# A change to a kernel

A Trainium2 kernel in raw Bass. Each change is traced through the code before it is run; then its result is given, and at the end why.

## The inputs

The reference program's inputs, by name, type and shape:

~~~text
x: float32 [4, 128, 512]
ctx_512: float32 [4, 2048, 256]
L0_xattn_Wq: float32 [512, 512]
L0_xattn_bq: float32 [512]
L0_xattn_Wk: float32 [256, 512]
L0_xattn_bk: float32 [512]
L0_xattn_Wv: float32 [256, 512]
L0_xattn_bv: float32 [512]
L0_attn_D: float32 [512]
L0_attn_Lambda_re: float32 [64]
L0_attn_Lambda_im: float32 [64]
L0_attn_log_dt: float32 [512]
L0_attn_W_re: float32 [512, 64]
L0_attn_W_im: float32 [512, 64]
L0_ffn_w_gate: float32 [512, 8]
L0_ffn_b_gate: float32 [8]
L0_ffn_W1: float32 [8, 512, 2048]
L0_ffn_b1: float32 [8, 2048]
L0_ffn_W2: float32 [8, 2048, 512]
L0_ffn_b2: float32 [8, 512]
~~~

## The kernel

This version passes the check below. Parts that the changes do not touch are left out, as marked.

~~~python
from contextlib import ExitStack
import concourse.bass as bass
from concourse import mybir
F32 = mybir.dt.float32
I32 = mybir.dt.int32
U32 = mybir.dt.uint32
ALU = mybir.AluOpType
ACT = mybir.ActivationFunctionType
AX = mybir.AxisListType.X
P = 128
NB, LQ, D = 4, 128, 512
LK, DC = 2048, 256
NS = 64
NE, DM = 8, 2048
DCH, CCH, MCH = D // P, DC // P, DM // P
KCH = LK // P
# ... lines 17 to 22 stand in the diff
NB2 = 4
NSLOT = 10
UNITS = 4
EPS = 1e-5
ROUND = 1.5 * 2.0 ** 23
TWO_PI = 6.283185307179586
TABLES = {}
# ... lines 30 to 40 stand in the diff
FILLS = [(S_BANK[d], ("wqk", d)) for d in range(DCH)] + [(O_BANK, ("bias",))]
# ... lines 42 to 78 stand in the diff
for _bank, _what in FILLS:
# ... lines 80 to 86 stand in the diff
    with ExitStack() as stack:
        def sb(name, shape, dt=F32):
            return stack.enter_context(nc.sbuf_tensor(name, shape, dt))
        def sem(name):
            return stack.enter_context(nc.semaphore(name))
        bank = stack.enter_context(nc.psum_tensor("bank", [P, 8, 512], F32))
        ring = sb("ring", [P, NSLOT, 4096])
        x_sb = sb("x_sb", [P, NB, D])
# ... lines 95 to 98 left out
        wri = late[:, 2 * D:4 * D].rearrange("p (k h) -> p k h", k=2)
        dt_sb = late[:, 4 * D:5 * D]
# ... lines 101 to 105 left out
        def table(name):
            lo, hi = TABLES[name]
            return tab[:, lo:hi]
        ident, ones = table("ident"), table("ones")
        ctx_sb = [ring[:, b, :].rearrange("p (k c) -> p k c", k=KCH) for b in range(NB)]
        a_sin = ring[:, 2:4, :].rearrange("p s (a h) -> p (s a) h", h=D)
        a_tab = ring[:, 6:8, :].rearrange("p s (a h) -> p (s a) h", h=D)
        b_tab = ring[:, 4, :].rearrange("p (b h) -> p b h", h=D)
        b_sin1 = ring[:, 5, :].rearrange("p (b h) -> p b h", h=D)
        k_parts = ring[:, 5, :].rearrange("p (b h) -> p b h", h=D)
        b_sin2 = work[:].rearrange("p (b h) -> p b h", h=D)
# ... lines 117 to 124 left out
        ctx_t = scratch[:, 4096:6144].rearrange("p (u c n) -> p u c n", u=2, c=CCH)
# ... lines 126 to 128 left out
        bv_sb = kfreq[:, 0, :]
# ... lines 130 to 133 left out
        round_v = hbuf[:].rearrange("p (a h) -> p a h", h=D)
        wv_sb = hbuf[:].rearrange("p (c n) -> p c n", c=CCH)
        hid_t = hbuf[:].rearrange("p (y m s) -> p y m s", y=2, m=HB_CH)
        round_g = small[:].rearrange("p (a h) -> p a h", h=D)
        k_time = small[:, 0:D]
# ... lines 139 to 141 left out
        b2_sb = [work[:, i * D:(i + 1) * D] for i in range(NB2)]
        hid, x_win_2d, y_raw = [work[:, 2048 + i * D:2560 + i * D] for i in range(2)], work[:, 3072:3584], work[:, 3584:4096]
        x_win = x_win_2d.rearrange("p (c n) -> p c n", c=DCH)
        y_tok = xn2
        _next = [0]
        def col(n):
# ... lines 148 to 154 stand in the diff
        bkq_sb = col(2 * DCH).rearrange("p (e k) -> p e k", k=2)
        bkq_prod, bkq_sum = col(DCH), col(1)
        qbias, wqb, q_bk = col(3), col(DCH), col(NB)
        qmax, rsum, nbias = col(NB * NQ), col(NB * NQ), col(NB)
        rmax, rmax_q, rtot = col(1), col(1), col(1)
# ... lines 160 to 180 left out
        win_i = icols[:, 0:NE + 1]
        off_i = icols[:, 9:17]
# ... lines 183 to 186 left out
        filled = [sem(f"bank{k}_filled") for k in range(8)]
        drained = [sem(f"bank{k}_drained") for k in range(8)]
        place_loaded = [sem(f"place{k}_loaded") for k in range(NSLOT)]
        params_loaded, tab_loaded, x_loaded = sem("params_loaded"), sem("tab_loaded"), sem("x_loaded")
        qk_loaded, bv_loaded, wri_loaded = sem("qk_loaded"), sem("bv_loaded"), sem("wri_loaded")
        wv_loaded, gate_loaded, d_loaded = sem("wv_loaded"), sem("gate_loaded"), sem("d_loaded")
        bias_loaded = sem("bias_loaded")
        b2_loaded = [sem(f"b2_{i}_loaded") for i in range(NB2)]
        dve_step = sem("dve_step")
        pool_step = sem("pool_step")
# ... lines 197 to 203 stand in the diff
        u_ready, spec_ready, xn2_ready = sem("u_ready"), sem("spec_ready"), sem("xn2_ready")
        hot_ready, lsub_ready, lexp_ready = sem("hot_ready"), sem("lsub_ready"), sem("lexp_ready")
        windows_ready, rows_ready = sem("windows_ready"), sem("rows_ready")
        onehot_ready, pad_ready, xw_ready = sem("onehot_ready"), sem("pad_ready"), sem("xw_ready")
        h_filled = [sem(f"h{p}_filled") for p in range(2)]
        h_copied = [sem(f"h{p}_copied") for p in range(2)]
        t_filled = [sem(f"t{p}_filled") for p in range(2)]
        h_ready = [sem(f"h{p}_ready") for p in range(2)]
        o_done = [sem(f"o{p}_done") for p in range(2)]
        y_copied, y_added, rows_sent = sem("y_copied"), sem("y_added"), sem("rows_sent")
        gathered = [sem(f"gathered{b}") for b in range(NB)]
        result_ready, result_sent = sem("result_ready"), sem("result_sent")
# ... lines 216 to 219 left out
        def after_fill(eng, what):
            b, n = FILL_NO[what]
            eng.wait_ge(filled[b], n)
# ... lines 223 to 232 left out
        def may_read(eng, what):
            after_fill(eng, what)
            return bank[:, FILL_NO[what][0], :]
        def did_read(ins, what):
            ins.then_inc(drained[FILL_NO[what][0]], 1)
        def sorted_tokens(eng, c, copy):
            src = may_read(eng, ("xs", c))
            did_read(copy(xs_t[:, c, 0:NB * P], src), ("xs", c))
        def window_row(offset, i):
            return nc.s_assert_within(offset + i * P, 0, NB * P,
                                      skip_runtime_bounds_check_because="windows cover only the tokens there are")
        def hidden_may_copy(eng, parity, w, k):
            eng.wait_ge(h_filled[parity], 2 * w + k + 3)
            eng.wait_ge(t_filled[parity], 2 * w + k + 1)
# ... lines 247 to 261 stand in the diff
                if u < 2:
                    src = w1[e].rearrange("(d p) m -> p d m", p=P)[:, :, u * 1024:(u + 1) * 1024]
                    dst = place.rearrange("p (d m) -> p d m", d=DCH)
                else:
                    src = w2[e].rearrange("(m p) n -> p m n", p=P)[:, (u - 2) * 8:(u - 1) * 8, :]
                    dst = place.rearrange("p (m n) -> p m n", m=8)
                sp.dma_start(dst, src).then_inc(place_loaded[weight_place(j)], 16)
            for j in range(NSLOT):
                if j == 0:
                    after_fill(sp, ("k1", 7))
# ... lines 272 to 276 left out
            sp.wait_ge(windows_ready, 1)
            last = [sp.value_load(win_i[0:1, e + 1:e + 2], min_val=0, max_val=MAXW) for e in range(NE)]
            def load_b2(e):
                sp.dma_start(b2_sb[e % NB2], b2[e].partition_broadcast(P)).then_inc(b2_loaded[e % NB2], 16)
# ... lines 281 to 283 left out
            for j in range(NSLOT, NE * UNITS):
                e, u = divmod(j - NSLOT, UNITS)
                if u == 0 and 1 <= e <= NE - NB2:
                    sp.wait_ge(y_added, last[e - 1] + 1)
                    sp.wait_ge(b2_loaded[e - 1], 16)
                    load_b2(e - 1 + NB2)
                sp.wait_ge((h_filled if u < 2 else o_done)[1], 2 * last[e] + 1 + u % 2)
                sp.wait_ge(place_loaded[weight_place(j)], 16 * (weight_count(j) - 1))
                load_unit(j)
            for b in range(NB):
                sp.wait_ge(result_ready, b + 1)
# ... lines 295 to 313 stand in the diff
            act.wait_ge(step_mag_ready, 1)
            for i in range(AH + BL):
# ... lines 316 to 333 stand in the diff
                    if b > 0:
                        after_fill(act, ("pT", b - 1, j))
                    src = may_read(act, ("s", b, j))
                    did_read(act.activation(probs[:, j * 512:(j + 1) * 512], src, ACT.Exp,
                                            bias=nbias[:, b:b + 1], accum_out=rsum[:, NQ * b + j:NQ * b + j + 1]),
                             ("s", b, j))
            def turned_gate_rows(b):
                src = may_read(act, ("x2T", b))
# ... lines 342 to 347 stand in the diff
                    if j % 2:
                        src = may_read(act, ("pT", b, j))
                        if b > 0:
                            after_fill(act, ("pv", b - 1))
# ... lines 352 to 376 stand in the diff
                        for k in range(2):
                            hidden_may_copy(act, 0, w, k)
                            act.activation(hid[0], bank[:, H_BANK[0], :], ACT.Identity).then_inc(h_copied[0], 1)
# ... lines 380 to 388 left out
                        act.activation(y_raw, bank[:, Y_BANK, :], ACT.Identity).then_inc(y_copied, 1)
        @block.vector
        def _(dve):
            steps = [0]
            def link(ins):
                steps[0] += 1
# ... lines 395 to 405 stand in the diff
                for i, t in enumerate(tiles):
                    link(dve.bn_stats(bn6, x_sb[:, t, :]))
                    link(dve.bn_aggr(mv[:, 2 * i:2 * i + 2], bn6))
                var = mv.rearrange("p (t k) -> p t k", k=2)[:, 0:n, 1:2]
                dve.tensor_scalar(var_eps[:, 0:n].unsqueeze(2), var, EPS, None, ALU.add).then_inc(var_ready, 1)
                norms[0] += 1
                dve.wait_ge(rstd_ready, norms[0])
                for i, t in enumerate(tiles):
# ... lines 414 to 421 stand in the diff
            for d in range(DCH):
                src = may_read(dve, ("wqk", d))
                dve.tensor_copy(wqk[:, d, :], src[:, 0:DC])
                did_read(dve.tensor_copy(wqb[:, d:d + 1], src[:, DC:DC + 1]), ("wqk", d))
            src = may_read(dve, ("bias",))
            did_read(dve.tensor_copy(qbias, src[:, 0:3]), ("bias",))
            for b in range(NB):
# ... lines 429 to 450 stand in the diff
                    if j >= 2:
                        after_fill(dve, ("s", b, j - 2))
                    elif b > 0:
                        after_fill(dve, ("s", b - 1, j + 2))
                    did_read(dve.tensor_copy(ctx_t[:, j % 2, c, :], src), ("ct", b, j, c))
            def quarter_max(b, j):
                src = may_read(dve, ("s", b, j))
                return dve.tensor_reduce(qmax[:, NQ * b + j:NQ * b + j + 1], src, AX, ALU.max)
            def row_bias(b):
# ... lines 460 to 482 stand in the diff
                own = table("own").unsqueeze(1).unsqueeze(1).to_broadcast([P, 8, BL, HG])
                for g in range(8):
                    src = may_read(dve, ("k1", g)).rearrange("p (g b h) -> p g b h", g=8, b=BL)
                    if g == 0:
                        dve.wait_ge(b_tab_ready, 1)
# ... lines 488 to 494 stand in the diff
                for i in range(2):
                    src = may_read(dve, ("k3", i))
                    did_read(dve.tensor_copy(kfreq[:, i, :], src), ("k3", i))
            def attention_out(b):
                src = may_read(dve, ("pv", b))
# ... lines 500 to 510 stand in the diff
                if b == 0:
                    dve.wait_ge(wr_done, 1)
                layer_norm([b], [u_sb]).then_inc(u_ready, 1)
            def freq_reads(b):
                uc, us = may_read(dve, ("uc", b)), may_read(dve, ("us", b))
                kc, ks = kfreq[:, 0, :], kfreq[:, 1, :]
                dve.tensor_tensor(prod1, uc, ks, ALU.mult)
                did_read(dve.tensor_tensor(y_cos, uc, kc, ALU.mult), ("uc", b))
                dve.tensor_tensor(prod2, us, ks, ALU.mult)
                did_read(dve.tensor_tensor(y_sin, us, kc, ALU.mult), ("us", b))
                after_read(dve, ("us", b))
                dve.tensor_tensor(y_cos, y_cos, prod2, ALU.subtract)
                dve.tensor_tensor(y_sin, y_sin, prod1, ALU.add).then_inc(spec_ready, 1)
# ... lines 524 to 528 left out
            def gate_reads(b):
                dve.wait_ge(gate_loaded, 32)
                src = may_read(dve, ("lg", b))
                did_read(dve.tensor_tensor(logits[:, b, :], src[:, 0:NE], bg_sb[:], ALU.add), ("lg", b))
            for b in range(NB):
                for j in range(NQ):
                    if j % 2 == 0:
                        src = may_read(dve, ("pT", b, j))
                        if b > 0:
                            after_fill(dve, ("pv", b - 1))
# ... lines 539 to 563 stand in the diff
            time_reads(3)
            gate_reads(3)
            def per_e(v):
                return v.unsqueeze(2).to_broadcast([P, NB, NE])
            after_read(dve, ("lg", 3))
            link(dve.tensor_reduce(lmax, logits, AX, ALU.max))
            link(dve.tensor_tensor(first, logits, per_e(lmax), ALU.is_equal))
            link(dve.tensor_tensor(first, first, table("rank_e").unsqueeze(1).to_broadcast([P, NB, NE]), ALU.mult))
            link(dve.tensor_reduce(fmax, first, AX, ALU.max))
            dve.tensor_tensor(hot, first, per_e(fmax), ALU.is_equal).then_inc(hot_ready, 1)
            dve.tensor_tensor(lsub, logits, per_e(lmax), ALU.subtract).then_inc(lsub_ready, 1)
# ... lines 575 to 588 left out
            dve.tensor_tensor(onehot.rearrange("p b (k s) -> p b k s", k=NB),
                              table("iota").unsqueeze(1).unsqueeze(1).to_broadcast([P, NB, NB, P]),
                              slot_k.unsqueeze(3).to_broadcast([P, NB, NB, P]), ALU.is_equal).then_inc(onehot_ready, 1)
            link(dve.tensor_scalar(nwin, nwin, ROUND, None, ALU.add))
            link(dve.tensor_scalar(nwin, nwin, ROUND, None, ALU.subtract))
            link(dve.tensor_tensor(cum_prod, before, nwin.unsqueeze(1).to_broadcast([P, NE + 1, NE]), ALU.mult))
            link(dve.tensor_reduce(cum9, cum_prod, AX, ALU.add))
            dve.tensor_copy(win_i, cum9).then_inc(windows_ready, 1)
            dve.tensor_copy(off_i, off9[:, 0:NE]).then_inc(windows_ready, 1)
            dve.tensor_copy(row_i, slot).then_inc(rows_ready, 1)
            one_ahead = [*h_copied, *t_filled, *h_ready, y_copied, y_added]
            for i, s in enumerate(one_ahead + 2 * (h_filled + o_done)):
                dve.memset(spare[:, i:i + 1], 0.0).then_inc(s, 1)
            dve.wait_ge(lexp_ready, 1)
# ... lines 603 to 621 stand in the diff
                            dve.tensor_copy(hid[1], bank[:, H_BANK[1], :]).then_inc(h_copied[1], 1)
                            dve.wait_ge(t_filled[1], 2 * w + k + 2)
                            dve.wait_ge(o_done[1], 2 * w + k + 2)
                            for i in range(HB_CH):
                                m = HB_CH * (2 * k + 1) + i
                                ins = dve.tensor_scalar(hid_t[:, 1, i, :], bank[:, T_BANK[1], i * P:(i + 1) * P],
                                                        b1_sb[:, e, m:m + 1], 0.0, ALU.add, ALU.max)
                            ins.then_inc(h_ready[1], 1)
            for b in range(NB):
                dve.wait_ge(gathered[b], 16)
                dve.scalar_tensor_tensor(out=x_sb[:, b, :], in0=y_tok[:, b, :], scalar=prob[:, b:b + 1],
                                         in1=x_sb[:, b, :], op0=ALU.mult, op1=ALU.add).then_inc(result_ready, 1)
        @block.gpsimd
        def _(pool):
            steps = [0]
            def link(ins):
                steps[0] += 1
                ins.then_inc(pool_step, 1)
                pool.wait_ge(pool_step, steps[0])
# ... lines 641 to 662 stand in the diff
            pool.wait_ge(b_sin_ready, 2)
# ... lines 664 to 669 stand in the diff
            bounds = [pool.value_load(win_i[0:1, e:e + 1], min_val=0, max_val=MAXW) for e in range(NE + 1)]
            offsets = [pool.value_load(off_i[0:1, e:e + 1], min_val=0, max_val=NB * P) for e in range(NE)]
            for e in range(NE):
                pool.wait_ge(b2_loaded[e % NB2], 16 * (e // NB2 + 1))
                with pool.If(bounds[e] < bounds[e + 1]):
                    with pool.Fori(bounds[e], bounds[e + 1]) as w:
                        first_row = window_row(offsets[e], w - bounds[e])
                        pool.wait_ge(y_copied, w + 2)
                        pool.wait_ge(rows_sent, 16 * w + 16)
                        pool.tensor_tensor(y_out, y_raw, b2_sb[e % NB2], ALU.add).then_inc(y_added, 1)
                        pool.wait_ge(y_added, w + 2)
                        pool.dma_start(y_rows[bass.ds(first_row, P), :], y_out).then_inc(rows_sent, 16)
            pool.wait_ge(rows_sent, 16 * bounds[NE] + 16)
# ... lines 683 to 689 left out
        def _(pe):
            def col_slice(c):
                return slice(c * P, (c + 1) * P)
            pe.wait_ge(qk_loaded, 48)
# ... lines 694 to 706 left out
            pe.wait_ge(tab_loaded, 16)
            pe.wait_ge(bkq_ready, 1)
            did_fill(pe.matmul(dst[:, 2:3], ones, bkq_sum, start=True, stop=True), ("bias",))
            pe.wait_ge(xn1_ready, 1)
# ... lines 711 to 730 left out
            def turn_context(b, j):
                if j == 0:
                    pe.wait_ge(place_loaded[b], 16)
                for c in range(CCH):
                    dst = may_fill(pe, ("ct", b, j, c))
                    for k in range(KPQ):
                        ins = pe.transpose(dst[:, col_slice(k)], ctx_sb[b][:, KPQ * j + k, col_slice(c)], ident)
                    did_fill(ins, ("ct", b, j, c))
# ... lines 739 to 760 left out
            def kernel_products():
                pe.wait_ge(a_tab_ready, 1)
                pe.wait_ge(b_tab_ready, 1)
                a_cols = a_tab.rearrange("p a (h g) -> p (a h) g", h=HG)
                b_cols = b_tab.rearrange("p b (h g) -> p (b h) g", h=HG)
                for g in range(8):
                    dst = may_fill(pe, ("k1", g))
                    for i in range(8):
                        ins = pe.matmul(dst[:, i * BL * HG:(i + 1) * BL * HG], a_cols[:, :, 8 * g + i],
                                        b_cols[:, :, 8 * g + i], start=True, stop=True)
                    did_fill(ins, ("k1", g))
                dst = may_fill(pe, ("k2",))
                after_read(pe, ("k1", 6))
                after_read(pe, ("k1", 7))
                pick = table("pick")
                for i in range(BL):
                    ins = pe.matmul(dst, pick[:, BL - 1 - i:BL - 1 - i + P], k_parts[:, i, :],
                                    start=i == 0, stop=i == BL - 1)
                did_fill(ins, ("k2",))
                after_read(pe, ("k2",))
                for i in range(2):
                    dst = may_fill(pe, ("k3", i))
                    did_fill(pe.matmul(dst, table(("cos_f", "sin_f")[i]), k_time, start=True, stop=True), ("k3", i))
            def values(b):
# ... lines 785 to 790 left out
                pe.wait_ge(wv_loaded, 16)
# ... lines 792 to 800 left out
            def to_time(b):
# ... lines 802 to 804 left out
                did_fill(pe.matmul(dst, table("sin_t"), y_sin, start=False, stop=True), ("y", b))
            def gate(b):
                pe.wait_ge(xn2_ready, b + 1)
                dst = may_fill(pe, ("x2T", b))
                for c in range(DCH):
                    ins = pe.transpose(dst[:, col_slice(c)], xn2[:, b, col_slice(c)], ident)
                did_fill(ins, ("x2T", b))
                dst = may_fill(pe, ("lg", b))
                pe.wait_ge(gate_loaded, 32)
                after_read(pe, ("x2T", b))
# ... lines 815 to 841 stand in the diff
            to_time(3)
            gate(3)
            dst = may_fill(pe, ("route",))
            pe.wait_ge(hot_ready, 1)
            for b in range(NB):
                for s in range(b + 1):
                    pe.matmul(dst[:, b * NE:(b + 1) * NE], ones if s < b else table("earlier"), hot[:, s, :],
# ... lines 849 to 888 left out
            pe.wait_ge(windows_ready, 2)
            bounds = [pe.value_load(win_i[0:1, e:e + 1], min_val=0, max_val=MAXW) for e in range(NE + 1)]
# ... lines 891 to 907 left out
def shape_tables():
    import numpy as np
    t = np.zeros((P, TABLE_COLS), np.float32)
    def put(name, value):
        lo, hi = TABLES[name]
        t[:, lo:hi] = value
    p = np.arange(P)
    angle = np.pi * (((2 * p[None, :] + 1) * p[:, None]) % (4 * P)) / (2 * P)
    put("ident", np.eye(P))
    put("ones", 1.0)
    put("cos_f", np.cos(angle))
    put("sin_f", np.sin(angle))
    put("cos_t", np.cos(angle.T) / P)
    put("sin_t", np.sin(angle.T) / P)
    put("pick", np.arange(P + BL - 1)[None, :] == (BL * (p // HG) + BL - 1)[:, None])
    put("own", np.arange(HG)[None, :] == (p % HG)[:, None])
    put("earlier", p[:, None] < p[None, :])
    put("iota", np.arange(P))
# ... lines 926 to 934 stand in the diff
    from concourse.bass_utils import run_bass_kernel_spmd
    g = {k: np.asarray(v) for k, v in inputs.items()}
    nc = bacc.Bacc("TRN2", target_bir_lowering=False, num_devices=1)
    w_re_t, w_im_t = g["L0_attn_W_re"].T, g["L0_attn_W_im"].T
    lam = np.stack([g["L0_attn_Lambda_re"], g["L0_attn_Lambda_im"]], 1)
    arrays = {
        "x": g["x"].reshape(NB * LQ, D),
# ... lines 942 to 945 left out
        "wv": g["L0_xattn_Wv"],
        "bv": g["L0_xattn_bv"],
        "log_dt": g["L0_attn_log_dt"],
        "w_ri": np.stack([np.concatenate([w_re_t, w_re_t]), np.concatenate([w_im_t, w_im_t])]),
        "lam": np.concatenate([lam, lam]),
        "d_skip": g["L0_attn_D"].reshape(1, D),
        "w_gate": g["L0_ffn_w_gate"],
        "b_gate": g["L0_ffn_b_gate"],
        "w1": g["L0_ffn_W1"],
# ... lines 955 to 960 stand in the diff
    args = [nc.dram_tensor(k, v.shape, mybir.dt.from_np(v.dtype), kind="ExternalInput").ap()
            for k, v in arrays.items()]
    out = nc.dram_tensor("out", (NB * LQ, D), F32, kind="ExternalOutput").ap()
    perceiver_layer(nc, *args, out)
    r = run_bass_kernel_spmd(nc, [arrays], core_ids=[0])
    return r.results[0]["out"].reshape(NB, LQ, D)
~~~

## The check

Each version is built for the chip and then run in the instruction-level simulator with its race detector on. The run must end, and the outputs must be finite and agree with the reference within bounds. A version can fail by a data race, a semaphore race, a deadlock, NaN or inf, wrong values, a read of memory that it has not written, or a refusal by the build. The simulator fills memory that was never written with NaN and refuses most reads of bytes that still belong to an earlier tile. The race detector takes semaphore waits and drains, with what follows from them, as order. Queue order serves between TensorE's matmuls and transposes, except in the row-tile case below; on another engine it does not order a compute instruction's write after an earlier compute instruction's read, whatever the distance. It also counts as data races, when nothing orders them, two engines on one PSUM bank and 32-partition quadrant, reads included; two matmuls from different row tiles of one tiling mode into one bank and quadrant; and two Pool instructions in which different Q7 cores both read or both write the same 16 partitions, the cores being counted from each operand's start partition. A wait on an engine's compute instruction covers its earlier compute instructions. Most reads of SBUF or PSUM bytes last written under another tensor's name are refused, padding included.

## Change 1, to the kernel above

~~~diff
--- before.py
+++ after.py
@@ -17,6 +17,7 @@
 NQ = 4
 KPQ = KCH // NQ
 AH, BL = 16, 8
+B_POOL = 4
 HG = P // AH
 MAXW = NE + (NB * LQ - NE) // P
 HB_CH = 4
@@ -30,11 +31,11 @@
 _at = 0
 for _name, _n in (("ident", P), ("ones", P), ("cos_f", P), ("sin_f", P), ("cos_t", P), ("sin_t", P),
                   ("pick", P + BL - 1), ("own", HG), ("earlier", P), ("iota", P), ("blocks", NB), ("rank_e", NE),
-                  ("before_e", (NE + 1) * NE), ("steps", AH + BL), ("phase", 3)):
+                  ("before_e", (NE + 1) * NE)):
     TABLES[_name] = (_at, _at + _n)
     _at += _n
 TABLE_COLS = _at
-COLS = 144
+COLS = 171
 S_BANK = [0, 1, 2, 3]
 T0, T1, T2, O_BANK = 4, 5, 6, 7
 H_BANK, T_BANK, Y_BANK = (4, 5), (6, 7), 0
@@ -42,37 +43,43 @@
 FILLS += [((T0, T1, T2, T0)[b], ("xnT", b)) for b in range(NB)]
 FILLS += [(S_BANK[c], ("q", c)) for c in range(CCH)] + [(O_BANK, ("qb",))]
 def _context_fills(b, j):
-    return [(T0, ("ct", b, j, 0)), (T1, ("ct", b, j, 1)), (S_BANK[j], ("s", b, j))]
+    return [(T0, ("ct", b, j, 0)), (T1, ("ct", b, j, 1))]
+def _score_fills(b, j):
+    return (_context_fills(b, j + 1) if j + 1 < NQ else []) + [(S_BANK[j], ("s", b, j))]
 def _kernel_fills():
     out = [((T0, T1)[g % 2], ("k1", g)) for g in range(8)]
     return out + [(T2, ("k2",)), (T0, ("k3", 0)), (T1, ("k3", 1))]
 def _value_fills(b):
-    return [(T2, ("anT", b)), (T0, ("av", b))]
+    return [(S_BANK[0] if b == NB - 1 else T2, ("anT", b)), (T0, ("av", b))]
 def _freq_fills(b):
     return [(T1, ("uc", b)), (T2, ("us", b))]
 def _time_fills(b):
     return [(T0, ("y", b))]
 def _gate_fills(b):
-    return [(T1, ("x2T", b)), (T2, ("lg", b))]
+    return [(T1, ("x2T", b)), (T2, ("lg", b))] if b == 0 else [(S_BANK[1], ("x2T", b)), (S_BANK[2], ("lg", b))]
+FILLS += _context_fills(0, 0)
 for _j in range(NQ):
-    FILLS += _context_fills(0, _j)
+    FILLS += _score_fills(0, _j)
+FILLS += _context_fills(1, 0)
 for _b in range(NB):
     for _j in range(NQ):
         FILLS.append((T2, ("pT", _b, _j)))
         if _b + 1 < NB:
-            FILLS += _context_fills(_b + 1, _j)
-    if _b == 1:
-        FILLS += _kernel_fills()
+            FILLS += _score_fills(_b + 1, _j)
+    if _b + 2 < NB:
+        FILLS += _context_fills(_b + 2, 0)
     if _b >= 1:
         FILLS += _value_fills(_b - 1)
     if _b >= 2:
         FILLS += _time_fills(_b - 2)
     FILLS.append((O_BANK, ("pv", _b)))
+    if _b == 1:
+        FILLS += _kernel_fills()
     if _b >= 1:
         FILLS += _freq_fills(_b - 1)
-    if _b >= 2:
-        FILLS += _gate_fills(_b - 2)
-FILLS += (_value_fills(3) + _time_fills(2) + _freq_fills(3) + _gate_fills(2) + _time_fills(3)
+    if _b == 2:
+        FILLS += _gate_fills(0)
+FILLS += (_value_fills(3) + _gate_fills(1) + _time_fills(2) + _freq_fills(3) + _gate_fills(2) + _time_fills(3)
           + _gate_fills(3) + [(T0, ("route",))] + [(S_BANK[c], ("xs", c)) for c in range(DCH)])
 FILL_NO = {}
 FILL_COUNT = [0] * 8
@@ -80,7 +87,7 @@
     FILL_COUNT[_bank] += 1
     FILL_NO[_what] = (_bank, FILL_COUNT[_bank])
 def perceiver_layer(nc, x, ctx, wq_t, wk_t, bkq, wv, bv, log_dt, w_ri, lam, d_skip,
-                    w_gate, b_gate, w1, b1, w2, b2, tables, out):
+                    w_gate, b_gate, w1, b1, w2, b2, times, tables, out):
     x_rows = x.rearrange("(b t) h -> t b h", t=P)
     out_rows = out.rearrange("(b t) h -> t b h", t=P)
     y_rows = nc.dram_tensor("y_rows", ((NB + 1) * P, D), F32, kind="Internal").ap()
@@ -148,7 +155,8 @@
             _next[0] += n
             assert _next[0] <= COLS
             return cols[:, _next[0] - n:_next[0]]
-        lam_c, decay = col(2), col(1)
+        lam_c, decay, times_c = col(2), col(1), col(AH + BL + 3)
+        step_l, phase_c = times_c[:, 0:AH + BL], times_c[:, AH + BL:]
         step_mag, step_ph = col(AH + BL), col(AH + BL)
         bn6, mv = col(6), col(2 * NB)
         rstd, var_eps, m_half = col(NB), col(NB), col(NB)
@@ -197,7 +205,9 @@
         dt_ready, step_mag_ready, step_ph_ready = sem("dt_ready"), sem("step_mag_ready"), sem("step_ph_ready")
         half_ready, zeros_ready, mags_ready = sem("half_ready"), sem("zeros_ready"), sem("mags_ready")
         a_phase_ready, b_phase_ready = sem("a_phase_ready"), sem("b_phase_ready")
-        a_sin_ready, b_sin_ready, wr_done = sem("a_sin_ready"), sem("b_sin_ready"), sem("wr_done")
+        b_phase_end_ready = sem("b_phase_end_ready")
+        a_sin_ready, b_sin_ready = sem("a_sin_ready"), sem("b_sin_ready")
+        wr_done, wi_done = sem("wr_done"), sem("wi_done")
         a_tab_ready, b_tab_ready = sem("a_tab_ready"), sem("b_tab_ready")
         var_ready, rstd_ready = sem("var_ready"), sem("rstd_ready")
         xn1_ready, bkq_ready, rmax_ready = sem("xn1_ready"), sem("bkq_ready"), sem("rmax_ready")
@@ -247,15 +257,16 @@
         block = stack.enter_context(nc.Block())
         @block.sync
         def _(sp):
-            sp.dma_start(x_sb[:], x_rows).then_inc(x_loaded, 16)
             sp.dma_start(wk_sb, wk_t.rearrange("(e p) c -> p e c", p=P)).then_inc(qk_loaded, 16)
             sp.dma_start(wq_sb, wq_t.rearrange("(e p) d -> p e d", p=P)).then_inc(qk_loaded, 16)
+            sp.dma_start(x_sb[:], x_rows).then_inc(x_loaded, 16)
             for b in range(NB):
                 if b == 2:
+                    sp.wait_ge(b_phase_end_ready, (BL - B_POOL) // 2)
+                    sp.dma_start(wv_sb, wv.rearrange("(c p) n -> p c n", p=P)).then_inc(wv_loaded, 16)
                     sp.wait_ge(a_tab_ready, 1)
                 sp.dma_start(ring[:, b, :], ctx[b].rearrange("(p k) c -> p (k c)", p=P)) \
                     .then_inc(place_loaded[b], 16)
-            sp.dma_start(wv_sb, wv.rearrange("(c p) n -> p c n", p=P)).then_inc(wv_loaded, 16)
             def load_unit(j):
                 e, u = divmod(j, UNITS)
                 place = ring[:, weight_place(j), :]
@@ -295,19 +306,20 @@
                 sp.dma_start(out_rows[:, b, :], x_sb[:, b, :]).then_inc(result_sent, 16)
             sp.wait_ge(result_sent, 16 * NB)
             sp.dma_start(cols[:, 0:2], lam).then_inc(params_loaded, 16)
-            sp.wait_ge(params_loaded, 48)
+            sp.wait_ge(params_loaded, 64)
         @block.scalar
         def _(act):
             act.dma_start(lam_c, lam).then_inc(params_loaded, 16)
             act.dma_start(dt_sb, log_dt.partition_broadcast(P)).then_inc(params_loaded, 16)
+            act.dma_start(times_c, times).then_inc(params_loaded, 16)
+            act.dma_start(bkq_sb, bkq.rearrange("(e p) k -> p e k", p=P)).then_inc(qk_loaded, 16)
             act.dma_start(tab[:], tables).then_inc(tab_loaded, 16)
+            act.dma_start(wri, w_ri.rearrange("k n h -> n k h")).then_inc(wri_loaded, 16)
             act.dma_start(bv_sb, bv.partition_broadcast(P)).then_inc(bv_loaded, 16)
-            act.dma_start(bkq_sb, bkq.rearrange("(e p) k -> p e k", p=P)).then_inc(qk_loaded, 16)
-            act.dma_start(wri, w_ri.rearrange("k n h -> n k h")).then_inc(wri_loaded, 16)
             act.dma_start(wg_sb[:], w_gate.rearrange("(c p) e -> p c e", p=P)).then_inc(gate_loaded, 16)
             act.dma_start(bg_sb[:], b_gate.partition_broadcast(P)).then_inc(gate_loaded, 16)
             act.dma_start(d_sb, d_skip).then_inc(d_loaded, 16)
-            act.wait_ge(params_loaded, 32)
+            act.wait_ge(params_loaded, 48)
             act.activation(decay, lam_c[:, 0:1], ACT.Exp).then_inc(dt_ready, 1)
             act.activation(dt_sb, dt_sb, ACT.Exp).then_inc(dt_ready, 1)
             act.wait_ge(dt_ready, 2)
@@ -316,18 +328,29 @@
                 dst = a_tab[:, i, :] if i < AH else b_tab[:, i - AH, :]
                 ins = act.activation(dst, dt_sb, ACT.Exp, scale=step_mag[:, i:i + 1])
             ins.then_inc(mags_ready, 1)
+            def a_sines(i):
+                act.wait_ge(a_phase_ready, 2 * i + 2)
+                sines = a_sin[:, 4 * i:4 * i + 4, :]
+                act.activation(sines, sines, ACT.Sin, scale=-TWO_PI).then_inc(a_sin_ready, 1)
+            def b_sines(i):
+                if i < 3:
+                    act.wait_ge(b_phase_ready, 2 * i + 2)
+                else:
+                    act.wait_ge(b_phase_end_ready, (BL - B_POOL) // 2)
+                sines = (b_sin1, b_sin2)[i // 2][:, 4 * (i % 2):4 * (i % 2) + 4, :]
+                act.activation(sines, sines, ACT.Sin, scale=-TWO_PI).then_inc(b_sin_ready, 1)
+            a_sines(0)
+            b_sines(0)
+            a_sines(1)
+            b_sines(1)
             after_read(act, ("bias",))
             for c in range(CCH):
                 src = may_read(act, ("q", c))
                 did_read(act.activation(q_t[:, c, :], src, ACT.Identity, bias=qbias[:, c:c + 1]), ("q", c))
-            for i in range(4):
-                act.wait_ge(a_phase_ready, 2 * i + 2)
-                sines = a_sin[:, 4 * i:4 * i + 4, :]
-                act.activation(sines, sines, ACT.Sin, scale=-TWO_PI).then_inc(a_sin_ready, 1)
-            for i in range(4):
-                act.wait_ge(b_phase_ready, 2 * i + 2)
-                sines = (b_sin1, b_sin2)[i // 2][:, 4 * (i % 2):4 * (i % 2) + 4, :]
-                act.activation(sines, sines, ACT.Sin, scale=-TWO_PI).then_inc(b_sin_ready, 1)
+            a_sines(2)
+            b_sines(2)
+            a_sines(3)
+            b_sines(3)
             def softmax_exp(b):
                 act.wait_ge(rmax_ready, b + 1)
                 for j in range(NQ):
@@ -342,6 +365,11 @@
                 if b > 0:
                     after_fill(act, ("lg", b - 1))
                 did_read(act.activation(xn2_t, src.rearrange("p (c n) -> p c n", c=DCH), ACT.Identity), ("x2T", b))
+            def context_copy(b, j):
+                src = may_read(act, ("ct", b, j, 1))
+                after_fill(act, ("s", b, j - 2) if j >= 2 else ("s", b - 1, j + 2))
+                did_read(act.activation(ctx_t[:, j % 2, 1, :], src, ACT.Identity), ("ct", b, j, 1))
+            context_copy(1, 0)
             softmax_exp(0)
             for b in range(NB):
                 for j in range(NQ):
@@ -352,25 +380,26 @@
                         did_read(act.activation(probs_t[:, KPQ * j:KPQ * j + KPQ, :],
                                                 src.rearrange("p (k n) -> p k n", k=KPQ), ACT.Identity),
                                  ("pT", b, j))
-                    if b + 1 < NB:
-                        src = may_read(act, ("ct", b + 1, j, 1))
-                        after_fill(act, ("s", b + 1, j - 2) if j >= 2 else ("s", b, j + 2))
-                        did_read(act.activation(ctx_t[:, j % 2, 1, :], src, ACT.Identity), ("ct", b + 1, j, 1))
+                    if b + 1 < NB and j + 1 < NQ:
+                        context_copy(b + 1, j + 1)
+                if b + 2 < NB:
+                    context_copy(b + 2, 0)
                 if b + 1 < NB:
                     softmax_exp(b + 1)
-                if b >= 2:
-                    turned_gate_rows(b - 2)
+                if b == 2:
+                    turned_gate_rows(0)
+            turned_gate_rows(1)
             turned_gate_rows(2)
             turned_gate_rows(3)
             after_fill(act, ("k3", 1))
             act.dma_start(b1_sb, b1).then_inc(bias_loaded, 16)
             act.wait_ge(lsub_ready, 1)
             act.activation(lexp, lsub, ACT.Exp).then_inc(lexp_ready, 1)
+            act.wait_ge(windows_ready, 2)
+            bounds = [act.value_load(win_i[0:1, e:e + 1], min_val=0, max_val=MAXW) for e in range(NE + 1)]
             for c in range(0, DCH, 2):
                 sorted_tokens(act, c, lambda dst, src: act.activation(dst, src, ACT.Identity))
             act.wait_ge(bias_loaded, 16)
-            act.wait_ge(windows_ready, 2)
-            bounds = [act.value_load(win_i[0:1, e:e + 1], min_val=0, max_val=MAXW) for e in range(NE + 1)]
             for e in range(NE):
                 with act.If(bounds[e] < bounds[e + 1]):
                     with act.Fori(bounds[e], bounds[e + 1]) as w:
@@ -395,11 +424,20 @@
                 ins.then_inc(dve_step, 1)
                 dve.wait_ge(dve_step, steps[0])
             dve.memset(m_half, -0.5).then_inc(half_ready, 1)
-            dve.wait_ge(tab_loaded, 16)
             dve.wait_ge(dt_ready, 2)
-            dve.tensor_scalar(step_mag, table("steps"), decay, -1.0, ALU.mult, ALU.mult).then_inc(step_mag_ready, 1)
-            dve.tensor_scalar(step_ph, table("steps"), lam_c[:, 1:2], 1.0 / TWO_PI, ALU.mult, ALU.mult) \
+            dve.tensor_scalar(step_mag, step_l, decay, -1.0, ALU.mult, ALU.mult).then_inc(step_mag_ready, 1)
+            dve.tensor_scalar(step_ph, step_l, lam_c[:, 1:2], 1.0 / TWO_PI, ALU.mult, ALU.mult) \
                 .then_inc(step_ph_ready, 1)
+            def phases(turns, first_step, shift, ready):
+                for k in range(2):
+                    ins = dve.tensor_scalar(turns[:, k, :], dt_sb, step_ph[:, first_step + k:first_step + k + 1], shift,
+                                            ALU.mult, ALU.add)
+                link(ins)
+                link(dve.tensor_scalar(round_v, turns, ROUND, None, ALU.add))
+                dve.scalar_tensor_tensor(out=turns, in0=round_v, scalar=ROUND, in1=turns, op0=ALU.subtract,
+                                         op1=ALU.subtract).then_inc(ready, 1)
+            def a_phases(i):
+                phases(a_sin[:, 2 * i:2 * i + 2, :], 2 * i, phase_c[:, 0:1], a_phase_ready)
             norms = [0]
             def layer_norm(tiles, dst):
                 n = len(tiles)
@@ -414,8 +452,13 @@
                     ins = dve.tensor_scalar(dst[i], x_sb[:, t, :], mv[:, 2 * i:2 * i + 1], rstd[:, i:i + 1],
                                             ALU.subtract, ALU.mult)
                 return ins
+            dve.wait_ge(step_ph_ready, 1)
+            for i in range(2):
+                a_phases(i)
             dve.wait_ge(x_loaded, 16)
             layer_norm(range(NB), [xn1[:, b, :] for b in range(NB)]).then_inc(xn1_ready, 1)
+            a_phases(2)
+            a_phases(3)
             dve.wait_ge(qk_loaded, 48)
             link(dve.tensor_tensor(bkq_prod, bkq_sb[:, :, 0], bkq_sb[:, :, 1], ALU.mult))
             dve.tensor_reduce(bkq_sum, bkq_prod, AX, ALU.add).then_inc(bkq_ready, 1)
@@ -429,22 +472,17 @@
                 src = may_read(dve, ("xnT", b))
                 did_read(dve.tensor_copy(xn1_t[:, :, b * P:(b + 1) * P], src.rearrange("p (c n) -> p c n", c=DCH)),
                          ("xnT", b))
-            dve.wait_ge(xn1_ready, 1)
-            dve.wait_ge(bv_loaded, 16)
-            link(dve.tensor_tensor(x_sb[:], x_sb[:], bv_sb.unsqueeze(1).to_broadcast([P, NB, D]), ALU.add))
+            for i in range(4, AH // 2):
+                a_phases(i)
+            for r in range(B_POOL, BL, 2):
+                phases(b_sin2[:, r:r + 2, :], AH + r, phase_c[:, 2:3], b_phase_end_ready)
+            def value_bias():
+                dve.wait_ge(xn1_ready, 1)
+                dve.wait_ge(bv_loaded, 16)
+                link(dve.tensor_tensor(x_sb[:], x_sb[:], bv_sb.unsqueeze(1).to_broadcast([P, NB, D]), ALU.add))
             src = may_read(dve, ("qb",))
             after_read(dve, ("bias",))
             did_read(dve.tensor_scalar(q_bk, src[:, 0:NB], qbias[:, 2:3], None, ALU.add), ("qb",))
-            dve.wait_ge(step_ph_ready, 1)
-            for i in range(AH // 2):
-                turns = a_sin[:, 2 * i:2 * i + 2, :]
-                for a in (2 * i, 2 * i + 1):
-                    ins = dve.tensor_scalar(a_sin[:, a, :], dt_sb, step_ph[:, a:a + 1], table("phase")[:, 0:1],
-                                            ALU.mult, ALU.add)
-                link(ins)
-                link(dve.tensor_scalar(round_v, turns, ROUND, None, ALU.add))
-                dve.scalar_tensor_tensor(out=turns, in0=round_v, scalar=ROUND, in1=turns, op0=ALU.subtract,
-                                         op1=ALU.subtract).then_inc(a_phase_ready, 1)
             def context_read(b, j):
                 for c in range(CCH if b == 0 else 1):
                     src = may_read(dve, ("ct", b, j, c))
@@ -460,23 +498,16 @@
                 link(dve.tensor_reduce(rmax, qmax[:, NQ * b:NQ * b + NQ], AX, ALU.max))
                 link(dve.tensor_tensor(rmax_q, rmax, q_bk[:, b:b + 1], ALU.add))
                 dve.tensor_tensor(nbias[:, b:b + 1], q_bk[:, b:b + 1], rmax_q, ALU.subtract).then_inc(rmax_ready, 1)
+            context_read(0, 0)
             for j in range(NQ):
-                context_read(0, j)
-                if j > 0:
-                    quarter_max(0, j - 1)
-            link(quarter_max(0, NQ - 1))
+                if j + 1 < NQ:
+                    context_read(0, j + 1)
+                ins = quarter_max(0, j)
+            link(ins)
             row_bias(0)
-            dve.wait_ge(mags_ready, 1)
-            for i in range(4):
-                dve.wait_ge(a_sin_ready, i + 1)
-                rows = slice(4 * i, 4 * i + 4)
-                ins = dve.tensor_tensor(a_tab[:, rows, :], a_tab[:, rows, :], a_sin[:, rows, :], ALU.mult)
-            ins.then_inc(a_tab_ready, 1)
+            context_read(1, 0)
             def b_table():
-                dve.wait_ge(b_sin_ready, 4)
-                dve.wait_ge(wri_loaded, 16)
-                link(dve.tensor_tensor(b_sin2, b_sin2, wri[:, 1, :].unsqueeze(1).to_broadcast([P, BL, D]), ALU.mult))
-                dve.wait_ge(wr_done, 1)
+                dve.wait_ge(wi_done, 1)
                 link(dve.tensor_tensor(b_sin1, b_sin1, b_sin2, ALU.add))
                 dve.tensor_tensor(b_tab, b_tab, b_sin1, ALU.mult).then_inc(b_tab_ready, 1)
             def kernel_reads():
@@ -488,7 +519,7 @@
                     dst = k_parts.rearrange("p b (h g) -> p g b h", h=HG)[:, 8 * g:8 * g + 8, :, :]
                     did_read(dve.tensor_tensor(dst, src, own, ALU.mult), ("k1", g))
                 src = may_read(dve, ("k2",))
-                dve.wait_ge(b_phase_ready, 8)
+                dve.wait_ge(b_phase_ready, (BL + B_POOL) // 2)
                 link(dve.tensor_copy(k_time, src))
                 dve.wait_ge(d_loaded, 16)
                 did_read(dve.tensor_tensor(k_time[0:1, :], k_time[0:1, :], d_sb, ALU.add), ("k2",))
@@ -500,11 +531,12 @@
                 link(dve.tensor_reduce(rtot, rsum[:, NQ * b:NQ * b + NQ], AX, ALU.add))
                 link(dve.reciprocal(rtot, rtot))
                 if b == 0:
-                    dve.wait_ge(b_phase_ready, 8)
+                    dve.wait_ge(b_phase_ready, (BL + B_POOL) // 2)
                 did_read(dve.tensor_scalar(an, src[:, 0:DC], rtot, None, ALU.mult), ("pv", b))
-            def value_reads(b):
+            def values_turned(b):
                 src = may_read(dve, ("anT", b))
                 did_read(dve.tensor_copy(an_t, src[:, 0:DC].rearrange("p (c n) -> p c n", c=CCH)), ("anT", b))
+            def values_added(b):
                 src = may_read(dve, ("av", b))
                 did_read(dve.tensor_tensor(x_sb[:, b, :], src, x_sb[:, b, :], ALU.add), ("av", b))
                 after_read(dve, ("av", b))
@@ -539,25 +571,34 @@
                         did_read(dve.tensor_copy(probs_t[:, KPQ * j:KPQ * j + KPQ, :],
                                                  src.rearrange("p (k n) -> p k n", k=KPQ)), ("pT", b, j))
                     if b + 1 < NB:
-                        context_read(b + 1, j)
+                        if j + 1 < NQ:
+                            context_read(b + 1, j + 1)
                         ins = quarter_max(b + 1, j)
                 if b + 1 < NB:
                     link(ins)
                     row_bias(b + 1)
+                if b + 2 < NB:
+                    context_read(b + 2, 0)
                 if b == 0:
+                    value_bias()
+                if b >= 1:
+                    values_turned(b - 1)
+                    values_added(b - 1)
+                if b == 1:
                     b_table()
-                if b == 1:
-                    kernel_reads()
-                if b >= 1:
-                    value_reads(b - 1)
                 if b >= 2:
                     time_reads(b - 2)
                 attention_out(b)
+                if b == 1:
+                    kernel_reads()
+                if b == 3:
+                    values_turned(3)
                 if b >= 1:
                     freq_reads(b - 1)
-                if b >= 2:
-                    gate_reads(b - 2)
-            value_reads(3)
+                if b == 2:
+                    gate_reads(0)
+            values_added(3)
+            gate_reads(1)
             time_reads(2)
             freq_reads(3)
             gate_reads(2)
@@ -603,19 +644,22 @@
             link(dve.tensor_reduce(psum_e, lexp, AX, ALU.add))
             link(dve.reciprocal(prob, psum_e))
             dve.memset(xs_t[:, :, NB * P:], 0.0).then_inc(pad_ready, 1)
+            dve.wait_ge(windows_ready, 2)
+            bounds = [dve.value_load(win_i[0:1, 0:1], min_val=0, max_val=MAXW)]
+            bounds.append(dve.value_load(win_i[0:1, 1:2], min_val=0, max_val=MAXW))
             for c in range(1, DCH, 2):
                 sorted_tokens(dve, c, dve.tensor_copy)
             for c in range(DCH):
                 after_read(dve, ("xs", c))
             dve.wait_ge(pad_ready, 1)
-            dve.wait_ge(windows_ready, 2)
-            bounds = [dve.value_load(win_i[0:1, e:e + 1], min_val=0, max_val=MAXW) for e in range(NE + 1)]
-            offsets = [dve.value_load(off_i[0:1, e:e + 1], min_val=0, max_val=NB * P) for e in range(NE)]
             dve.wait_ge(bias_loaded, 16)
             for e in range(NE):
+                if e > 0:
+                    bounds.append(dve.value_load(win_i[0:1, e + 1:e + 2], min_val=0, max_val=MAXW))
+                offset = dve.value_load(off_i[0:1, e:e + 1], min_val=0, max_val=NB * P)
                 with dve.If(bounds[e] < bounds[e + 1]):
                     with dve.Fori(bounds[e], bounds[e + 1]) as w:
-                        first_row = window_row(offsets[e], w - bounds[e])
+                        first_row = window_row(offset, w - bounds[e])
                         dve.tensor_copy(x_win, xs_t[:, :, bass.ds(first_row, P)]).then_inc(xw_ready, 1)
                         for k in range(2):
                             hidden_may_copy(dve, 1, w, k)
@@ -641,22 +685,22 @@
             def inverse_root(k):
                 pool.wait_ge(var_ready, k)
                 pool.tensor_tensor(rstd, var_eps, m_half, ALU.pow).then_inc(rstd_ready, 1)
-            pool.wait_ge(half_ready, 1)
-            inverse_root(1)
-            pool.wait_ge(tab_loaded, 16)
             pool.wait_ge(dt_ready, 2)
             pool.wait_ge(step_ph_ready, 1)
-            for i in range(2 * BL // 2):
+            for i in range((BL + B_POOL) // 2):
+                if i == 2:
+                    pool.wait_ge(half_ready, 1)
+                    inverse_root(1)
                 dst, r = (b_sin1, b_sin2)[i // 4], 2 * (i % 4)
                 turns = dst[:, r:r + 2, :]
                 for k in (r, r + 1):
                     ins = pool.tensor_scalar(dst[:, k, :], dt_sb, step_ph[:, AH + k:AH + k + 1],
-                                             table("phase")[:, 1 + i // 4:2 + i // 4], ALU.mult, ALU.add)
+                                             phase_c[:, 1 + i // 4:2 + i // 4], ALU.mult, ALU.add)
                 link(ins)
                 link(pool.tensor_scalar(round_g, turns, ROUND, 1.0, ALU.add, ALU.mult))
                 link(pool.tensor_scalar(round_g, round_g, -ROUND, 1.0, ALU.add, ALU.mult))
                 pool.tensor_tensor(turns, round_g, turns, ALU.subtract).then_inc(b_phase_ready, 1)
-            pool.wait_ge(b_phase_ready, 2 * BL // 2)
+            pool.wait_ge(b_phase_ready, (BL + B_POOL) // 2)
             pool.memset(y_out, 0.0).then_inc(zeros_ready, 1)
             pool.wait_ge(zeros_ready, 1)
             pool.dma_start(y_rows[NB * P:, :], y_out).then_inc(rows_sent, 16)
@@ -664,6 +708,15 @@
             pool.wait_ge(wri_loaded, 16)
             pool.tensor_tensor(b_sin1, b_sin1, wri[:, 0, :].unsqueeze(1).to_broadcast([P, BL, D]), ALU.mult) \
                 .then_inc(wr_done, 1)
+            pool.wait_ge(mags_ready, 1)
+            for i in range(4):
+                pool.wait_ge(a_sin_ready, i + 1)
+                rows = slice(4 * i, 4 * i + 4)
+                ins = pool.tensor_tensor(a_tab[:, rows, :], a_tab[:, rows, :], a_sin[:, rows, :], ALU.mult)
+            ins.then_inc(a_tab_ready, 1)
+            pool.wait_ge(b_sin_ready, 4)
+            pool.tensor_tensor(b_sin2, b_sin2, wri[:, 1, :].unsqueeze(1).to_broadcast([P, BL, D]), ALU.mult) \
+                .then_inc(wi_done, 1)
             for k in range(2 * NB):
                 inverse_root(k + 2)
             pool.wait_ge(windows_ready, 2)
@@ -815,27 +868,34 @@
                 for c in range(DCH):
                     ins = pe.matmul(dst[:, 0:NE], xn2_t[:, c, :], wg_sb[:, c, :], start=c == 0, stop=c == DCH - 1)
                 did_fill(ins, ("lg", b))
+            turn_context(0, 0)
             for j in range(NQ):
-                turn_context(0, j)
+                if j + 1 < NQ:
+                    turn_context(0, j + 1)
                 scores(0, j)
+            turn_context(1, 0)
             for b in range(NB):
                 for j in range(NQ):
                     turn_probs(b, j)
                     if b + 1 < NB:
-                        turn_context(b + 1, j)
+                        if j + 1 < NQ:
+                            turn_context(b + 1, j + 1)
                         scores(b + 1, j)
-                if b == 1:
-                    kernel_products()
+                if b + 2 < NB:
+                    turn_context(b + 2, 0)
                 if b >= 1:
                     values(b - 1)
                 if b >= 2:
                     to_time(b - 2)
                 probs_context(b)
+                if b == 1:
+                    kernel_products()
                 if b >= 1:
                     to_frequency(b - 1)
-                if b >= 2:
-                    gate(b - 2)
+                if b == 2:
+                    gate(0)
             values(3)
+            gate(1)
             to_time(2)
             to_frequency(3)
             gate(2)
@@ -926,9 +986,13 @@
     put("blocks", P * np.arange(NB))
     put("rank_e", NE - np.arange(NE))
     put("before_e", (np.arange(NE)[None, :] < np.arange(NE + 1)[:, None]).ravel())
-    put("steps", np.concatenate([BL * np.arange(AH), np.arange(BL)]))
-    put("phase", np.where(p[:, None] < NS, [[0.25, 0.25, 0.5]], [[0.0, 0.5, 0.75]]))
     return t
+def time_tables():
+    import numpy as np
+    p = np.arange(P)
+    times = np.tile(np.concatenate([BL * np.arange(AH), np.arange(BL)]), (P, 1))
+    turns = np.where(p[:, None] < NS, [[0.25, 0.25, 0.5]], [[0.0, 0.5, 0.75]])
+    return np.concatenate([times, turns], 1).astype(np.float32)
 def kernel(**inputs):
     import numpy as np
     import concourse.bacc as bacc
@@ -955,6 +1019,7 @@
         "b1": g["L0_ffn_b1"].reshape(NE, MCH, P).transpose(2, 0, 1),
         "w2": g["L0_ffn_W2"],
         "b2": g["L0_ffn_b2"],
+        "times": time_tables(),
         "tables": shape_tables(),
     }
     arrays = {f"in_{k}": np.ascontiguousarray(v) for k, v in arrays.items()}
~~~

### Trace

**1. Hunks in order.**
- `B_POOL = 4`.
- `steps` and `phase` leave the table; COLS goes from 144 to 171.
- FILLS is re-ordered; `anT` of b=3 and the gate fills of b≥1 go to S banks.
- `times` is a new input, held in `times_c`.
- New semaphores are `b_phase_end_ready` and `wi_done`.
- SP: x loads after wk/wq; wv loads before ctx 2, behind a wait.
- ACT: DMAs are re-ordered, sines interleaved, `context_copy` runs one quarter ahead, bounds load earlier.
- DVE: phases move earlier, it takes half of `b_sin2`, `value_bias` and `b_table` move later, values split, bounds load lazily.
- Pool: six phase pairs, then the a_tab and wi products.
- PE: context turns run one ahead, kernel products follow pv(1), gate(1) follows values(3).

**2. New columns.** `col(AH + BL + 3)` takes 27, and 144+27=171, so the assertion's room grows by exactly the need. `time_tables` gives 24 steps and 3 phases, [128,27], matching `step_l` and `phase_c`. The parameter order `b2, times, tables` equals the dictionary order. Three DMAs on `params_loaded` make 48, which ACT awaits; SP's final one makes 64. DVE and Pool read `times_c` after `dt_ready` 2, which ACT raises only after 48. Closed.

**3. Is the table still loaded before DVE reads it?** `dve.wait_ge(tab_loaded, 16)` is gone. The first table read seen on DVE is `own` in `kernel_reads`, after the `k1` fill. PE runs `pe.wait_ge(tab_loaded, 16)` before the bias matmul, far ahead of k1, so the fill carries the order.

**4. DVE phases.** `step_ph_ready` is awaited first. For i=0 two `tensor_scalar` write a_sin rows 0 and 1, `link` waits, `round_v` is written and linked, then the last op increments `a_phase_ready`. At i=1 `round_v` is rewritten while i=0's last op may still read it? The next `link(ins)` waits on a later DVE instruction, which covers that read. For r=4,6, `b_sin2` rows 4..7 use steps AH+4..AH+7 and `phase_c[:, 2:3]`; Pool's old i=6,7 gave `1+i//4`=2, the same column. The sign, rounded minus turns, also agrees.

**5. Pool phases.** The range is (8+4)//2=6: i=0..3 fill b_sin1, i=4,5 fill b_sin2 rows 0..3, disjoint from DVE's. At i=2 it runs `inverse_root(1)`, waiting for `var_ready`. DVE reaches that after a_phases 0 and 1 and x, needing nothing from Pool. The waits of 8 became 6 in both DVE places and on Pool. The location of `y_out` is not printed.

**6. ACT sines.** `a_sines(0)` waits 2, `a_sines(1)` waits 4; DVE gives 4 before the bias reads. `b_sines(1)` waits Pool 4. Then the q copies, `a_sines(2)` at 6, `b_sines(2)` at 6, `a_sines(3)` at 8 and `b_sines(3)` at end 2. DVE's phases 4..7 and its b phases wait on no sine, so there is no cycle. Pool's `b_sin_ready` 2 is met by both halves of b_sin1, since ACT's order is b0, b1, b2, b3.

**7. hbuf.** The wv DMA overwrites `round_v`. SP waits `b_phase_end_ready` (8-4)//2=2, the last op using it, and that completion covers the earlier ones. Ctx 2 and 3 overwrite a_sin; `a_tab_ready` comes from Pool's fourth product, after all four `a_sin_ready`. Does an earlier tensor share hbuf or ring 2..3 with the moved a_phases (xn1, wqk, wk)? Those views are in omitted lines; nothing printed shows an overlap.

**8. b_table.** DVE drops its own waits for `mags_ready`, `b_sin_ready` and `wri_loaded`, and the one for `wr_done` in `b_table`. `wi_done` comes from Pool after its waits for `mags_ready`, `b_sin_ready` and `wri_loaded`, and after the wr product. Could `u_sb`, written in `values_added(0)` before b_table, hit wri while Pool reads? Its layer_norm waits `rstd_ready` 2, which Pool raises after the wi product, so Pool is done.

**9. value_bias.** x_sb is changed after b=0's loop, before `values_added(0)` at b=1, and its link waits. bv_sb is kfreq row 0; the k3 copies into kfreq follow at b=1.

**10. Fill order against PE.** Opening: ct(0,0); ct(0,1), s(0,0); ct(0,2), s(0,1); ct(0,3), s(0,2); s(0,3); ct(1,0). PE agrees. For b=1: pT(1,j), ct(2,j+1), s(2,j), then ct(3,0), values(0), pv(1), kernel, freq(0). PE agrees. The tail, values 3, gate 1, time 2, freq 3, gate 2, time 3, gate 3, is the same in PE and DVE apart from DVE's early `values_turned(3)`.

**11. Context buffers.** ct(0,2) into slot 0 awaits s(0,0), which PE issues before filling ct(0,2). ct(b,0) awaits s(b-1,2) and ct(b,1) awaits s(b-1,3), both issued earlier. ACT's `context_copy(1,0)` precedes softmax_exp(0); it needs ct(1,0,1) and s(0,2), neither behind exp(0), since banks 0..3 first hold s(0,·). DVE does `row_bias(0)` without it. In the middle trip, b=1, ACT's context_copy(3,0) awaits s(2,2), filled in that loop.

**12. b=1 on DVE and PE.** PE values(0) fills anT, DVE turns it, PE fills av, DVE adds it and makes b_table, PE fills pv(1), DVE reads it, then k1 alternates T0 and T1. T1's last holder, ct(3,0,1), is drained by ACT. k2 on T2 follows anT(0), already drained. No cycle.

**13. Early values_turned(3).** DVE waits for anT(3) before reading uc(2) and us(2). Does PE need those reads first? anT(3) now lies in bank 0, whose s(3,0) ACT's exp drained after quarter_max. So PE proceeds; with T2 it would have waited on us(2). av(3) on T0 waits y(1), drained at b=3. an_t is free because `values_added(2)` saw av(2).

**14. Gate.** x2T(1) in bank 1 and lg(1) in bank 2 follow s(3,1) and s(3,2), drained. ACT's turned_gate_rows(1) awaits lg(0). gate(1) needs xn2_ready 2, from time_reads(1). DVE then takes av(3), lg(1), y(2), and spec for y(2) is already sent by freq_reads(2). The xs fills wait for these drains.

**15. Bounds.** DVE begins with bounds 0 and 1 and appends e+1 for e>0, so bounds[8] exists at e=7. `offset` is loaded outside the If. ACT's earlier `windows_ready` 2 precedes the xs copies, and DVE raises it before its own xs reads. The loads stay behind that wait.

**16. Forecast.** No fault follows from the printed lines. The riskiest new access is the wv DMA over `round_v`, closed by `sp.wait_ge(b_phase_end_ready, (BL - B_POOL) // 2)`. The remaining doubt is the unprinted overlays of hbuf and ring 2..3 under the earlier phases. A pass is expected.

Verdict before the run: it passes the check (chance of passing: 81 in 100).

### Result

The version passed the check.

## Why change 1 passed

A near version deadlocked:

~~~text
DeadlockException: Deadlock detected!
simulate(): machine quiescent with 9 timeline(s) still parked — deadlock:
  Core 0: PE waits for DVE, DVE waits for PE.
  The program has branches, so an instruction said to be still to come may never run.
  Core 0: PE is stuck at I-3196 (EventSemaphore, just before kernel.py:841): bank6_drained (Sem114) is 24 and must be >= 25. DVE I-1302 (TensorCopy, kernel.py:538) would add 1, but DVE is stuck at it; 5 more instructions would add to it.
[cut]
~~~

From that version to this one:

~~~diff
--- before.py
+++ after.py
@@ -51,5 +51,5 @@
     return out + [(T2, ("k2",)), (T0, ("k3", 0)), (T1, ("k3", 1))]
 def _value_fills(b):
-    return [(T2, ("anT", b)), (T0, ("av", b))]
+    return [(S_BANK[0] if b == NB - 1 else T2, ("anT", b)), (T0, ("av", b))]
 def _freq_fills(b):
     return [(T1, ("uc", b)), (T2, ("us", b))]
@@ -57,5 +57,5 @@
     return [(T0, ("y", b))]
 def _gate_fills(b):
-    return [(T1, ("x2T", b)), (T2, ("lg", b))]
+    return [(T1, ("x2T", b)), (T2, ("lg", b))] if b == 0 else [(S_BANK[1], ("x2T", b)), (S_BANK[2], ("lg", b))]
 FILLS += _context_fills(0, 0)
 for _j in range(NQ):
~~~

Rule from the code: fills of one PSUM bank go in `FILLS` order, and a new fill waits until the bank's earlier ones are drained. The riskiest change is `values_turned(3)` running before `freq_reads(2)` on DVE. PE issues `to_frequency(2)` before `values(3)`, so `("us", 2)` is filled before `("anT", 3)`.

In the near version both fills use T2, bank 6. That bank's fills before `("anT", 3)` are `xnT` 1, `pT` 16, `k2` 1, `anT` 3, `us` 3 and `lg` 1: 25 in all. PE therefore needs 25 drains, while `us(2)`, the 25th, still waits behind DVE's `tensor_copy` of `anT(3)`. The message agrees: `bank6_drained` is 24 and must be >= 25, and DVE is stuck at a TensorCopy that would add 1. The 5 more increments fit `us(2)`, `us(3)` and `lg(1)` to `lg(3)`. The message does not name the fills; the count makes them likely.

`S_BANK[0] if b == NB - 1 else T2` moves only `anT(3)` to bank 0. The last holder there is `s(3,0)`, drained by ACT's exp, which waits on `rmax_ready` and so follows DVE's `quarter_max(3, 0)`. PE then fills `anT(3)` without needing `us(2)` read. For b below 3, T2's previous fill is `pT(b + 1, 3)`, which ACT drains before DVE turns the values.

On a chip. No chip run of this version is shown, and a pass in the simulator leaves that open.

The trace in hindsight. The forecast was right, and step 13 decided it: "with T2 it would have waited on us(2)" is exactly the near version's hang. One reason in step 11 is false: "since banks 0..3 first hold s(0,·)". `FILLS` first puts `wqk` in all four banks and then `q` in banks 0 and 1; the conclusion stands, because those reads come earlier. Steps 5, 7 and 8 leaned on left-out layout. The pass settles the doubts over `y_out`, `hbuf` and ring overlays for the simulator run.

To carry over. When a consumer's read is moved ahead of another read, list the fills of its PSUM bank in order; if the read passed over drains an earlier fill of that bank, and a new fill waits until the bank's earlier ones are drained, producer and consumer wait on each other unless the fill changes bank or the order of the fills changes too.
